# A change to a kernel

A Trainium2 kernel in raw Bass. Each change is traced through the code before it is run; then its result is given, and at the end why.

## The inputs

From the reference program:

~~~python
kernel_name = 'mk_flamingo_gated_d4_seqx_r4_87e1f9'
~~~

The reference program's inputs, by name, type and shape:

~~~text
x: float32 [2, 1024, 256]
ctx_1024: float32 [2, 77, 256]
mask_1x1xSxS2_ik0: int32 [1, 1, 1024, 77]
g_xattn: float32 [4]
g_ffn: float32 [4]
L0_xattn_Wq: float32 [256, 256]
L0_xattn_bq: float32 [256]
L0_xattn_Wk: float32 [256, 256]
L0_xattn_bk: float32 [256]
L0_xattn_Wv: float32 [256, 256]
L0_xattn_bv: float32 [256]
L0_xattn_Wo: float32 [256, 256]
L0_xattn_bo: float32 [256]
L0_ffn_gate_w: float32 [16, 256]
L0_ffn_Wg: float32 [16, 512, 256]
L0_ffn_Wu: float32 [16, 512, 256]
L0_ffn_Wd: float32 [16, 256, 512]
L0_ffn_Ws_g: float32 [512, 256]
L0_ffn_Ws_u: float32 [512, 256]
L0_ffn_Ws_d: float32 [256, 512]
L1_xattn_Wq: float32 [64, 256]
L1_xattn_bq: float32 [64]
L1_xattn_Wk: float32 [64, 256]
L1_xattn_bk: float32 [64]
L1_xattn_Wv: float32 [256, 256]
L1_xattn_bv: float32 [256]
L1_ffn_w1: float32 [1024, 256]
L1_ffn_conv_w: float32 [1024, 1, 3]
L1_ffn_conv_b: float32 [1024]
L1_ffn_w2: float32 [256, 1024]
L2_xattn_W: float32 [256, 256]
L2_xattn_b: float32 [256]
L2_ffn_w_up: float32 [1024, 256]
L2_ffn_w_down: float32 [256, 1024]
L3_xattn_w_q: float32 [256, 256]
L3_xattn_w_k: float32 [256, 256]
L3_xattn_w_v: float32 [256, 256]
L3_xattn_w_o: float32 [256, 256]
L3_ffn_wg: float32 [8, 256]
L3_ffn_w1: float32 [8, 512, 256]
L3_ffn_w3: float32 [8, 512, 256]
L3_ffn_w2: float32 [8, 256, 512]
~~~

## The kernel

This version passes the check below. Parts that the changes do not touch are left out, as marked.

~~~python
from contextlib import ExitStack
import numpy as np
import concourse.bass as bass
from concourse import mybir
F32 = mybir.dt.float32
F32R = mybir.dt.float32r
BF16 = mybir.dt.bfloat16
I32 = mybir.dt.int32
U32 = mybir.dt.uint32
ALU = mybir.AluOpType
ACT = mybir.ActivationFunctionType
AX = mybir.AxisListType
P = 128
B, S, D = 2, 1024, 256
NT = B * S // P
TB = S // P
KT = D // P
L = 77
H, HD = 16, 16
CHUNKS = -(-H * L // P)
LN_EPS = 1e-5
# ... lines 22 to 24 left out
class Steps:
    def __init__(self, sem, base=0):
        self.sem, self.base, self.n = sem, base, 0
    def did(self, ins):
        self.n += 1
        return ins.then_inc(self.sem, 1)
    def last(self):
        return self.base + self.n
class Core:
    pass
def sbuf(nc, ctx, name, shape, dt=F32):
    _used[name] = _used.get(name, 0) + 1
    name = f"{name}_{_used[name]}"
    return ctx.enter_context(nc.sbuf_tensor(name, shape, dt))
def semaphores(nc, ctx, prefix, names):
    made = [ctx.enter_context(nc.semaphore(prefix + n)) for n in names.split()]
    _made.extend(made)
    return made
def lasting_semaphores(nc, ctx, prefix, names):
    return [ctx.enter_context(nc.semaphore(prefix + n)) for n in names.split()]
def clear_semaphores(nc):
    with nc.Block() as block:
        @block.gpsimd
        def _(pool):
# ... lines 49 to 55 stand in the diff
    K.ident = sbuf(nc, ctx, "ident", [P, P])
    K.identb = sbuf(nc, ctx, "identb", [P, P], BF16)
    K.zeros = sbuf(nc, ctx, "zeros", [P, D])
    K.ones = sbuf(nc, ctx, "ones", [P, P])
    K.head8 = sbuf(nc, ctx, "head8", [P, 8])
    K.headmask = sbuf(nc, ctx, "headmask", [P, 4])
    K.own = sbuf(nc, ctx, "own", [P, CHUNKS * 3])
    K.npow = sbuf(nc, ctx, "npow", [P, NT])
    K.hpow = sbuf(nc, ctx, "hpow", [P, NT])
    K.gate = sbuf(nc, ctx, "gates", [P, 2, 4])
    K.ctx_nat = sbuf(nc, ctx, "ctx_nat", [L, B, D])
    K.ctxT = sbuf(nc, ctx, "ctxT", [P, KT, B * L])
    K.ctxR = sbuf(nc, ctx, "ctxR", [P, KT, B, 3 * L])
# ... lines 69 to 84 stand in the diff
            pool.memset(K.own[:, :], 1.0).then_inc(s_const, 1)
            pool.memset(K.head8[:, :], HD ** -0.5).then_inc(s_const, 1)
            pool.memset(K.ones[:, :], 1.0).then_inc(s_const, 1)
            pool.memset(K.npow[:, :], -0.5).then_inc(s_const, 1)
            pool.memset(K.hpow[:, :], 0.5).then_inc(s_const, 1)
            pool.memset(K.zeros[:, :], 0.0).then_inc(s_const, 1)
# ... lines 91 to 95 left out
            for c in range(CHUNKS):
                own = K.own[:, 3 * c:3 * c + 3]
# ... lines 98 to 101 left out
            pool.affine_select(out=K.head8[:, :], in_=K.head8[:, :], compare_op=ALU.is_ge, fill=0.0,
                               base=HD - 1, pattern=[[HD, 8]], channel_multiplier=-1).then_inc(s_const, 1)
            for c in range(CHUNKS):
                own = K.own[:, 3 * c:3 * c + 3]
                pool.affine_select(out=own, in_=own, compare_op=ALU.is_ge, fill=0.0,
                                   base=L - 1 - c * P + min(c * P // L, H - 3) * L,
                                   pattern=[[L, 3]], channel_multiplier=-1).then_inc(s_const, 1)
# ... lines 109 to 115 stand in the diff
                                     K.ctx_nat[:, b, k * P:(k + 1) * P], K.ident[0:L, 0:L])
            m.then_inc(s_tr, 1)
        @block.scalar
        def _(act):
            act.wait_ge(s_ctx, 32)
            act.activation(K.gate[:, :, :], K.gate[:, :, :], ACT.Tanh).then_inc(s_dve, 1)
        @block.vector
        def _(dve):
            dve.wait_ge(s_const, 8)
            dve.tensor_copy(K.identb[:, :], K.ident[:, :]).then_inc(s_dve, 1)
            dve.wait_ge(s_tr, 1)
            dve.tensor_copy(K.ctxT[:, :, :].rearrange("p k c -> p (k c)"), K.ps[:, 0, 0:KT * B * L]).then_inc(s_dve, 1)
# ... lines 128 to 132 left out
class Weights:
    def __init__(self, nc, ctx, ins):
        self.nc, self.ctx, self.ins, self.loads = nc, ctx, ins, []
# ... lines 136 to 139 left out
    def rows(self, name):
        src = self.ins[name].rearrange("(k p) o -> p k o", p=P)
        return self.add(name, list(src.shape), src)
    def experts(self, name):
        src = self.ins[name].rearrange("e (k p) o -> p e k o", p=P)
# ... lines 145 to 148 left out
    def same(self, name):
        return self.add(name, list(self.ins[name].shape), self.ins[name])
    def repeated(self, name, n=P):
        return self.add(name, [n, self.ins[name].shape[0]], self.ins[name].partition_broadcast(n))
class Norm:
    def __init__(self, nc, ctx, K, tag, loads, ternary=False, to_dram=None, prefetch=(), banks=range(8),
                 loaded=None):
        self.K, self.loads, self.ternary, self.to_dram, self.prefetch = K, loads, ternary, to_dram, prefetch
        self.banks = banks
        self.have_stats, K.have_stats = K.have_stats, True
        self.s_stat, self.s_vec, self.s_pow, self.rows, self.s_tr, self.turned, self.s_out, self.loaded = semaphores(
            nc, ctx, tag, "stat vec pow rows tr turned out weights")
        self.all_loaded = 16 * len(loads)
        if loaded is not None:
            self.loaded, self.all_loaded = loaded
# ... lines 164 to 166 left out
        K, nv, st, s_vec = self.K, self.K.nv, self.K.st, self.s_vec
# ... lines 168 to 185 left out
        scale = nv[:, 7, :]
# ... lines 187 to 202 left out
    def gpsimd(self, pool):
        nv = self.K.nv
        pool.wait_ge(self.s_vec, 7)
        pool.tensor_tensor(nv[:, 7, :], nv[:, 6, :], self.K.npow[:, :], ALU.pow).then_inc(self.s_pow, 1)
        if self.ternary:
            pool.wait_ge(self.s_vec, 10)
            pool.tensor_tensor(nv[:, 9, :], nv[:, 8, :], self.K.hpow[:, :], ALU.pow).then_inc(self.s_pow, 1)
    def sync(self, sp):
        for dst, src in self.loads:
            sp.dma_start(dst, src).then_inc(self.loaded, 16)
        for dst, src, sem in self.prefetch:
# ... lines 214 to 222 left out
    def tensor(self, pe):
        K = self.K
        for t in range(NT):
# ... lines 226 to 232 left out
            if t % 2:
                m.then_inc(self.s_tr, 1)
    def scalar(self, act):
        K = self.K
        for u in range(NT // 2):
# ... lines 238 to 252 stand in the diff
        vblk = sbuf(nc, c, tag + "vblk", [P, B, NC, 3, HV])
        qT = sbuf(nc, c, tag + "qT", [P, KT, S])
        sm = sbuf(nc, c, tag + "sm", [P, 2, H * L])
        pr = sbuf(nc, c, tag + "pr", [P, 2, H * L])
        pT = sbuf(nc, c, tag + "pT", [P, 2, NC, P])
        mx = sbuf(nc, c, tag + "mx", [P, 2, H])
        rden = sbuf(nc, c, tag + "rden", [P, 2, H])
        on = sbuf(nc, c, tag + "on", [P, 2, D])
        oT = sbuf(nc, c, tag + "oT", [P, D])
        if bo is not None:
            gbo = sbuf(nc, c, tag + "gbo", [P, D])
            bvb = sbuf(nc, c, tag + "bvb", [P, KT, P])
# ... lines 265 to 306 stand in the diff
                                      start=True, stop=(mask is None), skip_group_check=True)
                    if mask is not None:
                        for g in range(4):
                            m = pe.matmul(ps[:, g, 0:G4].rearrange("p (h k) -> p h k", h=4), K.identb[:, :],
# ... lines 311 to 378 stand in the diff
                        act.activation(kT[:, ct, :], ps[:, 4, ct * 256:ct * 256 + B * L], ACT.Copy).then_inc(s_kt, 1)
# ... lines 380 to 508 stand in the diff
    with ExitStack() as c:
        kp = sbuf(nc, c, tag + "kp", [QK, B * L])
        v = sbuf(nc, c, tag + "v", [L, B, D])
# ... lines 512 to 514 left out
        s_kv, s_kvb, s_a, s_ab, s_ps, s_z, s_y, s_x = semaphores(nc, c, tag, "kv kvb a ab s_ps z y x")
        gate = K.gate[:, 0, layer:layer + 1]
        groups = B * S // 512
# ... lines 518 to 545 left out
                def scores(g):
                    b = g * 512 // S
                    if g >= 2:
                        pe.wait_ge(s_z, g - 1)
                    for k in range(KT):
                        m = pe.matmul(ps[0:L, 4 + g % 2, :], a[:, k, b * L:(b + 1) * L],
                                      K.xnT[:, k, g * 512:(g + 1) * 512], start=(k == 0), stop=(k == KT - 1))
                    m.then_inc(s_ps, 1)
# ... lines 554 to 599 left out
    ps = K.ps
# ... lines 601 to 604 left out
        sm = sbuf(nc, c, tag + "sm", [P, 2, 4, L])
        pr = sbuf(nc, c, tag + "pr", [P, 2, 4, L])
        pT = sbuf(nc, c, tag + "pT", [L, 2, 512])
        vec = sbuf(nc, c, tag + "vec", [P, 2, 4, 4])
        s_e, s_eb, s_a, s_ab, s_ps, s_mx, s_sh, s_p, s_sum, s_c, s_tp, s_tb, s_y, s_x = semaphores(
            nc, c, tag, "e eb a ab s_ps mx sh p sum c tp tb y x")
        gate = K.gate[:, 0, layer:layer + 1]
        groups = B * S // 512
# ... lines 613 to 695 left out
                def front(g):
                    dve.wait_ge(s_ps, g + 1)
                    sc = ps[:, g % 2, 0:4 * L].rearrange("p (i k) -> p i k", i=4)
                    dve.tensor_reduce(vec[:, g % 2, 0, :], sc, AX.X, ALU.max).then_inc(s_mx, 1)
                    dve.wait_ge(s_mx, g + 1)
                    if g >= 2:
                        dve.wait_ge(s_p, g - 1)
                    dve.tensor_tensor(sm[:, g % 2, :, :], sc, vec[:, g % 2, 0, :].unsqueeze(2).broadcast_to([P, 4, L]),
                                      ALU.subtract).then_inc(s_sh, 1)
# ... lines 705 to 735 left out
def bitnet_ffn(nc, ctx, K, tag, norm, layer, w1, w2, cw, cbias):
    F = 1024
    FT = F // P
    ps = K.ps
# ... lines 740 to 748 left out
        vec = sbuf(nc, c, tag + "vec", [P, 8, NT])
        wv = sbuf(nc, c, tag + "wv", [P, 4, 2])
# ... lines 751 to 758 left out
        qT = sbuf(nc, c, tag + "qT", [P, 2, F], BF16)
        part = sbuf(nc, c, tag + "part", [P, 2, 32])
# ... lines 761 to 764 left out
        gate = K.gate[:, 1, layer:layer + 1]
# ... lines 766 to 818 left out
                    def turn(i):
                        if i >= 2:
                            pe.wait_ge(qf_sb, b * TB + i - 1)
                        for f in range(FT):
                            m = pe.transpose(ps[:, TURNED[i % 2] + f // 4, (f % 4) * P:(f % 4 + 1) * P],
                                             act_s[:, f, i * P:(i + 1) * P], K.ident[:, :])
                        m.then_inc(t_ps, 1)
# ... lines 826 to 962 left out
                    def residual(i):
                        dve.wait_ge(y_ps, b * TB + i + 1)
                        xt = K.x[:, b * TB + i, :]
                        dve.scalar_tensor_tensor(xt, ps[:, 7, 0:D], tv[:, 4, i:i + 1], xt, ALU.mult,
                                                 ALU.add).then_inc(x_done, 1)
                        dve.wait_ge(x_done, b * TB + i + 2)
                        dve.bn_stats(K.st[:, b * TB + i, :], xt)
# ... lines 970 to 983 left out
def ternary_ffn(nc, ctx, K, tag, norm, layer, wu, wd):
    F = 1024
# ... lines 986 to 988 left out
    ps = K.ps
# ... lines 990 to 993 left out
        wv = sbuf(nc, c, tag + "wv", [P, 4, 2])
# ... lines 995 to 1001 left out
        vec = sbuf(nc, c, tag + "vec", [P, 5, 4])
        part = sbuf(nc, c, tag + "part", [P, 2, 32])
        (s_part,) = semaphores(nc, c, tag, "part")
        s_set, s_sum, x_hi, x_lo, u_ps, h_sb, h_hi, h_lo, h_sq, q_step, q_ps, vstep, rms, y_ps, x_done = semaphores(
            nc, c, tag, "set sum x_hi x_lo u_ps h_sb h_hi h_lo h_sq q_step q_ps vstep rms y_ps xd")
        gate = K.gate[:, 1, layer:layer + 1]
# ... lines 1008 to 1127 left out
def expert_choice_ffn(nc, ctx, K, tag, norm, layer, gw, sg, su, sd, wg_d, wu_d, wd_d, xn_dram, acc_dram):
    E, F = 16, 512
# ... lines 1130 to 1133 left out
    ps = K.ps
# ... lines 1135 to 1139 left out
        sc = sbuf(nc, c, tag + "sc", [P, TB, B, E])
        vec = sbuf(nc, c, tag + "vec", [P, 3, NT])
# ... lines 1142 to 1164 left out
        gate = K.gate[:, 1, layer:layer + 1]
# ... lines 1166 to 1396 left out
def top2_ffn(nc, ctx, K, tag, norm, layer, gw, w1, w3, w2, n_weights, xn_dram, acc_dram, out):
    E, F, TOP = 8, 512, 2
    FT = F // P
    ps = K.ps
# ... lines 1401 to 1403 left out
    gate = K.gate[:, 1, layer:layer + 1]
    with ExitStack() as c:
# ... lines 1406 to 1569 left out
        with ExitStack() as r:
# ... lines 1571 to 1580 left out
            with nc.Block() as block:
# ... lines 1582 to 1616 left out
                    def turn(k):
                        pe.wait_ge(xt_sb, k + 1)
                        for p in range(2):
                            pe.wait_ge(x_in[p], 16 * k + 16)
                            for n in range(KT):
                                m = pe.transpose(ps[:, X_BANK, (p * KT + n) * P:(p * KT + n + 1) * P],
                                                 xs[p][:, n * P:(n + 1) * P], K.ident[:, :])
                        m.then_inc(xt_ps, 1)
# ... lines 1625 to 1673 left out
                def _(dve):
# ... lines 1675 to 1700 left out
                    dve.sem_inc(xt_sb, 1)
                    copy_turned(0)
                    with dve.Fori(0, NPAIR - 1) as k:
                        pair(k, False)
                    pair(NPAIR - 1, True)
# ... lines 1706 to 1712 stand in the diff
        K.rows_given = lasting_semaphores(nc, ctx, "rows_given", "0 1")
        early = Weights(nc, ctx, ins)
        wq2, wk2, wv2 = early.same("L1_xattn_Wq"), early.rows("L1_xattn_Wk"), early.rows("L1_xattn_Wv")
        bq2, bk2, bv2 = early.same("L1_xattn_bq"), early.same("L1_xattn_bk"), early.repeated("L1_xattn_bv", 1)
        wT4, wn4, bc4 = early.rows("L2_xattn_W"), early.rows("L2_xattn_Wn"), early.same("L2_xattn_b")
        w6 = [early.rows("L3_xattn_w_" + n) for n in "qkvo"]
        (early_in,) = lasting_semaphores(nc, ctx, "early_", "in")
        all_early = (early_in, 16 * len(early.loads))
# ... lines 1721 to 1734 stand in the diff
            gw, sg, su, sd = (w.rows("L0_ffn_" + n) for n in ("gate_w", "Ws_g", "Ws_u", "Ws_d"))
            xn_dram = nc.dram_tensor("xn_rows_1", (B * S, D), F32, kind="Internal").ap()
            acc_dram = nc.dram_tensor("acc_rows_1", (B * S, D), F32, kind="Internal").ap()
# ... lines 1738 to 1755 left out
        with ExitStack() as sub:
# ... lines 1757 to 1760 left out
            ternary_ffn(nc, sub, K, "f5_", norm, 2, wu, wd)
        late = Weights(nc, ctx, ins)
        w1, w3 = (late.experts("L3_ffn_" + n) for n in ("w1", "w3"))
# ... lines 1764 to 1772 stand in the diff
            gw = w.rows("L3_ffn_wg")
            w2 = down.experts("L3_ffn_w2")
            xn_dram = nc.dram_tensor("xn_rows_7", (B * S, D), F32, kind="Internal").ap()
            acc_dram = nc.dram_tensor("acc_rows_7", (B * S + P, D), F32, kind="Internal").ap()
            norm = Norm(nc, sub, K, "n7_", w.loads, banks=range(4, 8),
                        prefetch=[(dst, src, K.experts_in) for dst, src in down.loads])
# ... lines 1779 to 1812 left out
~~~

## The check

Each version is built for the chip and then run in the instruction-level simulator with its race detector on. The run must end, and the outputs must be finite and agree with the reference within bounds. A version can fail by a data race, a semaphore race, a deadlock, NaN or inf, wrong values, a read of memory that it has not written, or a refusal by the build. The simulator fills memory that was never written with NaN and refuses most reads of bytes that still belong to an earlier tile.

## Change 1, to the kernel above

~~~diff
--- before.py
+++ after.py
@@ -49,7 +49,7 @@
             for sem in _made:
                 pool.sem_clear(sem)
     _made.clear()
-def load_and_constants(nc, ctx, K, ins):
+def constants(nc, ctx, K):
     K.ps = ctx.enter_context(nc.psum_tensor("ps", [P, 8, 512], F32))
     K.x = sbuf(nc, ctx, "x_sb", [P, NT, D])
     K.xn = sbuf(nc, ctx, "xn_sb", [P, NT, D])
@@ -69,16 +69,26 @@
     K.st = sbuf(nc, ctx, "bn_st", [P, NT, 6])
     K.nv = sbuf(nc, ctx, "norm_vec", [P, 10, NT])
     K.have_stats = False
-    K.x_in = semaphores(nc, ctx, "x_in", "0 1")
+    K.x_in = semaphores(nc, ctx, "x_in", "0 1 2 3")
+def load(nc, ctx, K, ins, first, second, rest):
     s_const, s_ctx, s_tr, s_dve = semaphores(nc, ctx, "load_", "const ctx tr dve")
     with nc.Block() as block:
         @block.sync
         def _(sp):
+            def quarter(q):
+                b, h = q // 2, q % 2
+                sp.dma_start(K.x[:, 4 * q:4 * q + 4, :],
+                             ins["x"][b, h * 512:(h + 1) * 512].rearrange("(t p) d -> p t d", p=P)).then_inc(K.x_in[q], 16)
             sp.dma_start(K.ctx_nat[:, :, :], ins["ctx_1024"].rearrange("b k d -> k b d")).then_inc(s_ctx, 16)
+            quarter(0)
+            for loads, sem in (first, second):
+                for dst, src in loads:
+                    sp.dma_start(dst, src).then_inc(sem, 16)
+            for q in range(1, 4):
+                quarter(q)
             sp.dma_start(K.gate[:, :, :], ins["gates"].partition_broadcast(P)).then_inc(s_ctx, 16)
-            for b in range(B):
-                sp.dma_start(K.x[:, b * TB:(b + 1) * TB, :],
-                             ins["x"][b].rearrange("(t p) d -> p t d", p=P)).then_inc(K.x_in[b], 16)
+            for dst, src in rest[0]:
+                sp.dma_start(dst, src).then_inc(rest[1], 16)
         @block.gpsimd
         def _(pool):
             pool.memset(K.ident[:, :], 0.0).then_inc(s_const, 1)
@@ -109,7 +119,7 @@
         @block.tensor
         def _(pe):
             pe.wait_ge(s_const, 8)
-            pe.wait_ge(s_ctx, 32)
+            pe.wait_ge(s_ctx, 16)
             for b in range(B):
                 for k in range(KT):
                     m = pe.transpose(K.ps[:, 0, (k * B + b) * L:(k * B + b + 1) * L],
@@ -238,15 +248,59 @@
             act.wait_ge(self.s_tr, u + 1)
             act.activation(K.xnT[:, :, 2 * u * P:(2 * u + 2) * P],
                            K.ps[:, self.bank(u), :].rearrange("p (k c) -> p k c", k=KT), ACT.Copy).then_inc(self.turned, 1)
-def multihead(nc, ctx, K, tag, norm, layer, wq, wk, wv, wo, bq=None, bk=None, bvc=None, bo=None, mask=None):
+class Rows:
+    def __init__(self, nc, ctx, K, tag, groups):
+        self.K, self.groups = K, groups
+        self.s_vec, self.s_pow, self.s_shift, self.by_dve, self.by_act = semaphores(
+            nc, ctx, tag, "vec pow shift by_dve by_act")
+    def moments(self, dve, g):
+        nv, st = self.K.nv, self.K.st
+        lo, hi = self.groups[g]
+        t = slice(lo, hi)
+        v = Steps(self.s_vec, 7 * g)
+        v.did(dve.tensor_tensor(nv[:, 0, t], st[:, t, 1], st[:, t, 4], ALU.add))
+        v.did(dve.tensor_tensor(nv[:, 1, t], st[:, t, 1], st[:, t, 4], ALU.subtract))
+        v.did(dve.tensor_tensor(nv[:, 2, t], st[:, t, 2], st[:, t, 5], ALU.add))
+        dve.wait_ge(self.s_vec, v.last())
+        v.did(dve.tensor_scalar(nv[:, 3, t], nv[:, 0, t], 0.5, None, ALU.mult))
+        v.did(dve.tensor_tensor(nv[:, 4, t], nv[:, 1, t], nv[:, 1, t], ALU.mult))
+        dve.wait_ge(self.s_vec, v.last())
+        v.did(dve.scalar_tensor_tensor(nv[:, 5, t], nv[:, 4, t], D / 4.0, nv[:, 2, t], ALU.mult, ALU.add))
+        dve.wait_ge(self.s_vec, v.last())
+        v.did(dve.tensor_scalar(nv[:, 6, t], nv[:, 5, t], 1.0 / D, LN_EPS, ALU.mult, ALU.add))
+    def root(self, pool, g):
+        nv = self.K.nv
+        lo, hi = self.groups[g]
+        pool.wait_ge(self.s_vec, 7 * g + 7)
+        pool.tensor_tensor(nv[:, 7, lo:hi], nv[:, 6, lo:hi], self.K.npow[:, lo:hi], ALU.pow).then_inc(self.s_pow, 1)
+    def shift(self, dve, g):
+        nv = self.K.nv
+        lo, hi = self.groups[g]
+        dve.wait_ge(self.s_pow, g + 1)
+        dve.scalar_tensor_tensor(nv[:, 8, lo:hi], nv[:, 3, lo:hi], -1.0, nv[:, 7, lo:hi], ALU.mult,
+                                 ALU.mult).then_inc(self.s_shift, 1)
+    def on_dve(self, dve, lo, hi):
+        K, nv = self.K, self.K.nv
+        with dve.Fori(lo, hi) as t:
+            dve.tensor_scalar(K.xn[:, t, :], K.x[:, t, :], nv[:, 3, bass.ds(t, 1)], nv[:, 7, bass.ds(t, 1)],
+                              ALU.subtract, ALU.mult).then_inc(self.by_dve, 1)
+    def on_act(self, act, lo, hi):
+        K, nv = self.K, self.K.nv
+        with act.Fori(lo, hi) as t:
+            act.activation(K.xn[:, t, :], K.x[:, t, :], ACT.Identity, bias=nv[:, 8, bass.ds(t, 1)],
+                           scale=nv[:, 7, bass.ds(t, 1)]).then_inc(self.by_act, 1)
+def multihead(nc, ctx, K, tag, layer, wq, wk, wv, wo, k_in, q_in, rest_in, bq=None, bk=None, bvc=None, bo=None,
+              mask=None, first=False, prefetch=()):
     NC = -(-H * L // P)
     HV = HD + 1
-    first = [min(c * P // L, H - 3) for c in range(NC)]
+    head0 = [min(c * P // L, H - 3) for c in range(NC)]
     rows = [min(P, H * L - c * P) for c in range(NC)]
     G4 = 4 * L
     RG = 64
     rounds = [(0, 4), (4, 8), (8, NC)]
     ps = K.ps
+    groups = [(4 * g, 4 * g + 4) for g in range(4)] if first else [(0, 4), (4, NT)]
+    norm = Rows(nc, ctx, K, tag + "n_", groups)
     with ExitStack() as c:
         kT = sbuf(nc, c, tag + "kT", [P, KT, B * L])
         kblk = sbuf(nc, c, tag + "kblk", [P, B, KT, G4])
@@ -265,42 +319,55 @@
         if mask is not None:
             mi = sbuf(nc, c, tag + "mi", [P, TB, L], I32)
             mb = sbuf(nc, c, tag + "mb", [P, TB, L], BF16)
-        (s_mask, s_kv, s_kt, s_vc, s_set, s_bvb, s_bo, s_bias, q_ps, q_sb, s_ready, s_used, sh_step, p_in, p_ready,
-         pt_ps, pt_sb, o_ready, n_step, o_used, on_ready, oT_ps, oT_sb, y_ready, x_done) = semaphores(
-            nc, ctx, tag, "mask kv kt vc set bvb bo bias q_ps q_sb s_ready s_used sh_step p_in p_ready "
-            "pt_ps pt_sb o_ready n_step o_used on_ready oT_ps oT_sb y_ready x_done")
+        (s_mask, s_stat, s_kv, s_kt, s_tr, s_turned, s_kblk, s_vc, s_vblk, s_bvb, s_bo, s_gbo, s_bias, q_ps, q_sb,
+         s_ready, s_used, sh_step, p_in, p_ready, pt_ps, pt_sb, o_ready, n_step, on_ready, oT_ps, oT_sb, y_ready,
+         x_done) = semaphores(
+            nc, ctx, tag, "mask stat kv kt tr turned kblk vc vblk bvb bo gbo bias q_ps q_sb "
+            "s_ready s_used sh_step p_in p_ready pt_ps pt_sb o_ready n_step on_ready oT_ps oT_sb y_ready x_done")
         gate = K.gate[:, 0, layer:layer + 1]
-        SET = B * KT + 2 * B + (mask is not None)
+        KBLK = KT + (mask is not None)
         with nc.Block() as block:
             @block.sync
             def _(sp):
-                norm.sync(sp)
                 if mask is not None:
                     sp.dma_start(mi[:, :, :], mask.rearrange("(t p) k -> p t k", p=P)).then_inc(s_mask, 16)
+                for dst, src, sem in prefetch:
+                    sp.dma_start(dst, src).then_inc(sem, 16)
             @block.tensor
             def _(pe):
-                pe.wait_ge(norm.loaded, norm.all_loaded)
-                for ct in range(KT):
-                    for k in range(KT):
-                        m = pe.matmul(ps[:, 4, ct * 256:ct * 256 + B * L], wk[:, k, ct * P:(ct + 1) * P],
-                                      K.ctxT[:, k, :], start=(k == 0), stop=(k == KT - 1))
-                m.then_inc(s_kv, 1)
-                for b in range(B):
+                def turn_rows(u):
+                    for t in (2 * u, 2 * u + 1):
+                        if t < TB:
+                            pe.wait_ge(norm.by_dve, t + 1)
+                        else:
+                            pe.wait_ge(norm.by_act, t - TB + 1)
+                        if u >= 2:
+                            pe.wait_ge(s_turned, u - 1)
+                        for k in range(KT):
+                            m = pe.transpose(ps[:, 6 + u % 2, (2 * k + t % 2) * P:(2 * k + t % 2 + 1) * P],
+                                             K.xn[:, t, k * P:(k + 1) * P], K.ident[:, :])
+                    m.then_inc(s_tr, 1)
+                def queries(b, half, banks):
+                    pe.wait_ge(s_turned, 4 * b + 2 * half + 2)
+                    lo = b * S + half * 512
+                    for ct in range(KT):
+                        for k in range(KT):
+                            m = pe.matmul(ps[:, banks[ct], :], wq[:, k, ct * P:(ct + 1) * P],
+                                          K.xnT[:, k, lo:lo + 512], start=(k == 0), stop=(k == KT - 1))
+                        m.then_inc(q_ps, 1)
+                def values_of(b):
                     for part in range(NC):
                         lo = part * P % L
                         for k in range(KT):
                             m = pe.matmul(ps[:, 6 + b, part * 3 * HD:(part + 1) * 3 * HD], K.ctxR[:, k, b, lo:lo + P],
-                                          wv[:, k, first[part] * HD:(first[part] + 3) * HD],
+                                          wv[:, k, head0[part] * HD:(head0[part] + 3) * HD],
                                           start=(k == 0), stop=(k == KT - 1))
                     m.then_inc(s_vc, 1)
-                if bo is not None:
-                    pe.wait_ge(s_bvb, 1)
-                    for k in range(KT):
-                        m = pe.matmul(ps[:, 5, 0:D], bvb[:, k, :], wo[:, k, :], start=(k == 0), stop=(k == KT - 1))
-                    m.then_inc(s_bo, 1)
-                norm.tensor(pe)
-                def scores(b, i):
-                    pe.wait_ge(s_used, b * TB + i + 1)
+                def scores(n):
+                    b, i = n // TB, n % TB
+                    if n:
+                        pe.wait_ge(s_used, n)
+                    pe.wait_ge(q_sb, 4 * b + (2 if i < 4 else 4))
                     for g in range(4):
                         r = slice(g % 2 * RG, (g % 2 + 1) * RG)
                         m = pe.matmul(ps[:, g, 0:G4], qT[r, g // 2, i * P:(i + 1) * P], kblk[r, b, g // 2, :],
@@ -311,68 +378,115 @@
                                           mb[:, i, :].unsqueeze(1).broadcast_to([P, 4, L]),
                                           start=False, stop=True, skip_group_check=True)
                     m.then_inc(s_ready, 1)
-                def turn(b, i, which):
-                    pe.wait_ge(p_ready, b * TB + i + 1)
+                def turn(n, which):
+                    pe.wait_ge(p_ready, n + 1)
                     for r in which:
                         lo, hi = rounds[r]
-                        if r != 1:
-                            pe.wait_ge(pt_sb, b * 3 * TB + 3 * i + (r == 2) + 1)
+                        if r == 2:
+                            pe.wait_ge(pt_sb, 3 * n + 1)
+                        elif n:
+                            pe.wait_ge(pt_sb, 3 * n)
                         for part in range(lo, hi):
-                            n = rows[part]
-                            m = pe.transpose(ps[0:n, 4 + r % 2, (part - lo) * P:(part - lo + 1) * P],
-                                             pr[:, i % 2, part * P:part * P + n], K.ident[:, :])
+                            w = rows[part]
+                            m = pe.transpose(ps[0:w, 4 + r % 2, (part - lo) * P:(part - lo + 1) * P],
+                                             pr[:, n % 2, part * P:part * P + w], K.ident[:, :])
                         m.then_inc(pt_ps, 1)
-                def values(b, i):
-                    pe.wait_ge(o_used, b * TB + i + 1)
+                def values(n):
+                    if n:
+                        pe.wait_ge(on_ready, n)
                     for r, (lo, hi) in enumerate(rounds):
-                        pe.wait_ge(pt_sb, b * 3 * TB + 3 * i + r + 2)
+                        pe.wait_ge(pt_sb, 3 * n + r + 1)
                         for part in range(lo, hi):
-                            n, h = rows[part], first[part]
-                            m = pe.matmul(ps[:, 6, h * HV:(h + 3) * HV], pT[0:n, i % 2, part, :],
-                                          vblk[0:n, b, part, :, :].rearrange("p j c -> p (j c)"),
+                            w, h = rows[part], head0[part]
+                            m = pe.matmul(ps[:, 6, h * HV:(h + 3) * HV], pT[0:w, n % 2, part, :],
+                                          vblk[0:w, n // TB, part, :, :].rearrange("p j c -> p (j c)"),
                                           start=(part == 0), stop=(part == NC - 1), skip_group_check=True)
                     m.then_inc(o_ready, 1)
-                def turn_heads(b, i):
-                    pe.wait_ge(on_ready, b * TB + i + 1)
-                    pe.wait_ge(x_done, b * TB + i + 1)
+                def turn_heads(n):
+                    pe.wait_ge(on_ready, n + 1)
+                    if n:
+                        pe.wait_ge(x_done, n)
                     for k in range(KT):
-                        m = pe.transpose(ps[:, 7, k * P:(k + 1) * P], on[:, i % 2, k * P:(k + 1) * P], K.ident[:, :])
+                        m = pe.transpose(ps[:, 7, k * P:(k + 1) * P], on[:, n % 2, k * P:(k + 1) * P], K.ident[:, :])
                     m.then_inc(oT_ps, 1)
-                def project(b, i):
-                    pe.wait_ge(oT_sb, b * TB + i + 1)
+                def project(n):
+                    pe.wait_ge(oT_sb, n + 1)
                     for k in range(KT):
                         m = pe.matmul(ps[:, 7, D:2 * D], oT[:, k * P:(k + 1) * P], wo[:, k, :],
                                       start=(k == 0), stop=(k == KT - 1))
                     m.then_inc(y_ready, 1)
-                pe.wait_ge(norm.turned, NT // 2)
-                for b in range(B):
-                    pe.wait_ge(x_done, b * TB + 1)
-                    for n in range(4):
-                        for k in range(KT):
-                            m = pe.matmul(ps[:, n, :], wq[:, k, (n // 2) * P:(n // 2 + 1) * P],
-                                          K.xnT[:, k, b * S + (n % 2) * 512:b * S + (n % 2 + 1) * 512],
-                                          start=(k == 0), stop=(k == KT - 1))
-                        m.then_inc(q_ps, 1)
-                    pe.wait_ge(q_sb, b * 4 + 4)
-                    pe.wait_ge(s_set, SET)
-                    pe.wait_ge(s_used, b * TB + 1)
-                    scores(b, 0)
-                    scores(b, 1)
-                    for i in range(TB):
-                        if i + 2 < TB:
-                            scores(b, i + 2)
-                        turn(b, i, (0, 1))
-                        if i:
-                            turn_heads(b, i - 1)
-                        turn(b, i, (2,))
-                        values(b, i)
-                        if i:
-                            project(b, i - 1)
-                    turn_heads(b, TB - 1)
-                    project(b, TB - 1)
+                pe.wait_ge(*k_in)
+                for ct in range(KT):
+                    for k in range(KT):
+                        m = pe.matmul(ps[:, 4, ct * 256:ct * 256 + B * L], wk[:, k, ct * P:(ct + 1) * P],
+                                      K.ctxT[:, k, :], start=(k == 0), stop=(k == KT - 1))
+                m.then_inc(s_kv, 1)
+                turn_rows(0)
+                turn_rows(1)
+                pe.wait_ge(*q_in)
+                queries(0, 0, (0, 1))
+                turn_rows(2)
+                turn_rows(3)
+                pe.wait_ge(s_kblk, KBLK)
+                scores(0)
+                pe.wait_ge(s_kt, KT)
+                queries(0, 1, (4, 5))
+                for u in range(4, 8):
+                    turn_rows(u)
+                pe.wait_ge(*rest_in)
+                pe.wait_ge(s_turned, 8)
+                values_of(0)
+                scores(1)
+                values_of(1)
+                if bo is not None:
+                    pe.wait_ge(s_bvb, 1)
+                    pe.wait_ge(q_sb, 4)
+                    for k in range(KT):
+                        m = pe.matmul(ps[:, 5, 0:D], bvb[:, k, :], wo[:, k, :], start=(k == 0), stop=(k == KT - 1))
+                    m.then_inc(s_bo, 1)
+                    pe.wait_ge(s_gbo, 1)
+                pe.wait_ge(q_sb, 4)
+                for n in range(NT):
+                    if n == TB - 2:
+                        pe.wait_ge(s_used, n + 2)
+                        queries(1, 0, (0, 1))
+                        queries(1, 1, (2, 3))
+                    elif n + 2 < NT:
+                        scores(n + 2)
+                    turn(n, (0, 1))
+                    if n:
+                        turn_heads(n - 1)
+                    else:
+                        pe.wait_ge(s_vblk, 2 * B)
+                    turn(n, (2,))
+                    values(n)
+                    if n:
+                        project(n - 1)
+                    if n == TB - 2:
+                        pe.wait_ge(s_kblk, KBLK + KT)
+                        pe.wait_ge(q_sb, 8)
+                        scores(n + 2)
+                turn_heads(NT - 1)
+                project(NT - 1)
             @block.scalar
             def _(act):
-                act.wait_ge(norm.loaded, norm.all_loaded)
+                def copy_rows(u):
+                    act.wait_ge(s_tr, u + 1)
+                    act.activation(K.xnT[:, :, 2 * u * P:(2 * u + 2) * P],
+                                   ps[:, 6 + u % 2, :].rearrange("p (k c) -> p k c", k=KT), ACT.Copy).then_inc(s_turned, 1)
+                def copy_queries(b, half, banks):
+                    for ct in range(KT):
+                        act.wait_ge(q_ps, 4 * b + 2 * half + ct + 1)
+                        dst = qT[:, ct, half * 512:(half + 1) * 512]
+                        if bq is None:
+                            act.activation(dst, ps[:, banks[ct], :], ACT.Copy).then_inc(q_sb, 1)
+                        else:
+                            act.activation(dst, ps[:, banks[ct], :], ACT.Identity, bias=bq[:, ct:ct + 1]).then_inc(q_sb, 1)
+                def exps(n):
+                    act.wait_ge(p_in, n + 1)
+                    if n >= 2:
+                        act.wait_ge(pt_ps, 3 * (n - 1))
+                    act.activation(pr[:, n % 2, :], sm[:, n % 2, :], ACT.Exp).then_inc(p_ready, 1)
                 act.wait_ge(s_kv, 1)
                 for ct in range(KT):
                     if bk is None:
@@ -380,129 +494,146 @@
                     else:
                         act.activation(kT[:, ct, :], ps[:, 4, ct * 256:ct * 256 + B * L], ACT.Identity,
                                        bias=bk[:, ct:ct + 1]).then_inc(s_kt, 1)
-                norm.scalar(act)
-                def exps(b, i):
-                    act.wait_ge(p_in, b * TB + i + 1)
-                    if i >= 2:
-                        act.wait_ge(pt_ps, b * 3 * TB + 3 * (i - 1))
-                    act.activation(pr[:, i % 2, :], sm[:, i % 2, :], ACT.Exp).then_inc(p_ready, 1)
-                for b in range(B):
-                    act.wait_ge(x_done, b * TB + 1)
-                    for n in range(4):
-                        act.wait_ge(q_ps, b * 4 + n + 1)
-                        dst = qT[:, n // 2, (n % 2) * 512:(n % 2 + 1) * 512]
-                        if bq is None:
-                            act.activation(dst, ps[:, n, :], ACT.Copy).then_inc(q_sb, 1)
+                copy_rows(0)
+                copy_rows(1)
+                if bq is not None:
+                    act.wait_ge(*q_in)
+                copy_queries(0, 0, (0, 1))
+                copy_rows(2)
+                copy_rows(3)
+                act.wait_ge(norm.s_shift, len(groups) - (2 if first else 1))
+                norm.on_act(act, TB, NT)
+                copy_queries(0, 1, (4, 5))
+                exps(0)
+                for u in range(4, 8):
+                    copy_rows(u)
+                for n in range(NT):
+                    if n + 1 < NT:
+                        exps(n + 1)
+                    if n == TB - 2:
+                        copy_queries(1, 0, (0, 1))
+                        copy_queries(1, 1, (2, 3))
+                    for r, (lo, hi) in enumerate(rounds):
+                        if n and r == 2:
+                            act.wait_ge(oT_ps, n)
+                            act.activation(oT[:, :], ps[:, 7, 0:D], ACT.Copy).then_inc(oT_sb, 1)
+                        act.wait_ge(pt_ps, 3 * n + r + 1)
+                        if n >= 2 and r == 0:
+                            act.wait_ge(o_ready, n - 1)
+                        if r < 2:
+                            act.activation(pT[:, n % 2, lo:hi, :].rearrange("p a b -> p (a b)"),
+                                           ps[:, 4 + r, :], ACT.Copy).then_inc(pt_sb, 1)
                         else:
-                            act.activation(dst, ps[:, n, :], ACT.Identity,
-                                           bias=bq[:, n // 2:n // 2 + 1]).then_inc(q_sb, 1)
-                    exps(b, 0)
-                    for i in range(TB):
-                        if i + 1 < TB:
-                            exps(b, i + 1)
-                        for r, (lo, hi) in enumerate(rounds):
-                            if i and r == 2:
-                                act.wait_ge(oT_ps, b * TB + i)
-                                act.activation(oT[:, :], ps[:, 7, 0:D], ACT.Copy).then_inc(oT_sb, 1)
-                            act.wait_ge(pt_ps, b * 3 * TB + 3 * i + r + 1)
-                            if i >= 2 and r == 0:
-                                act.wait_ge(o_ready, b * TB + i - 1)
-                            if r < 2:
-                                act.activation(pT[:, i % 2, lo:hi, :].rearrange("p a b -> p (a b)"),
-                                               ps[:, 4 + r, :], ACT.Copy).then_inc(pt_sb, 1)
-                            else:
-                                act.activation(pT[:, i % 2, lo, :], ps[:, 4, 0:P], ACT.Copy)
-                                act.activation(pT[0:rows[-1], i % 2, lo + 1, :], ps[0:rows[-1], 4, P:2 * P],
-                                               ACT.Copy).then_inc(pt_sb, 1)
-                    act.wait_ge(oT_ps, b * TB + TB)
-                    act.activation(oT[:, :], ps[:, 7, 0:D], ACT.Copy).then_inc(oT_sb, 1)
+                            act.activation(pT[:, n % 2, lo, :], ps[:, 4, 0:P], ACT.Copy)
+                            act.activation(pT[0:rows[-1], n % 2, lo + 1, :], ps[0:rows[-1], 4, P:2 * P],
+                                           ACT.Copy).then_inc(pt_sb, 1)
+                act.wait_ge(oT_ps, NT)
+                act.activation(oT[:, :], ps[:, 7, 0:D], ACT.Copy).then_inc(oT_sb, 1)
             @block.gpsimd
             def _(pool):
-                norm.gpsimd(pool)
-                if bo is not None:
-                    pool.wait_ge(s_bias, 2)
-                    pool.wait_ge(s_set, SET)
-                    pool.wait_ge(norm.rows, NT)
-                    pool.tensor_tensor(K.x[:, :, :], K.x[:, :, :],
-                                       gbo[:, :].unsqueeze(1).broadcast_to([P, NT, D]), ALU.add).then_inc(s_bias, 1)
+                for g in range(len(groups)):
+                    norm.root(pool, g)
             @block.vector
             def _(dve):
-                norm.vector(dve)
-                dve.wait_ge(norm.loaded, norm.all_loaded)
-                s = Steps(s_set)
-                if bo is not None:
-                    dve.tensor_copy(bvb[:, :, :], bvc[:, :].unsqueeze(2).broadcast_to([P, KT, P])).then_inc(s_bvb, 1)
-                dve.wait_ge(s_kt, KT)
-                dve.sem_inc(x_done, 1)
-                for b in range(B):
+                def keys(b):
                     for ct in range(KT):
-                        s.did(dve.tensor_tensor(
-                            kblk[:, b, ct, :].rearrange("p (h k) -> p h k", h=4),
-                            kT[:, ct, b * L:(b + 1) * L].unsqueeze(1).broadcast_to([P, 4, L]),
-                            K.headmask[:, :].unsqueeze(2).broadcast_to([P, 4, L]), ALU.mult))
+                        dve.tensor_tensor(kblk[:, b, ct, :].rearrange("p (h k) -> p h k", h=4),
+                                          kT[:, ct, b * L:(b + 1) * L].unsqueeze(1).broadcast_to([P, 4, L]),
+                                          K.headmask[:, :].unsqueeze(2).broadcast_to([P, 4, L]), ALU.mult).then_inc(s_kblk, 1)
+                def value_blocks(b):
+                    dve.tensor_copy(vblk[:, b, :, :, HD].rearrange("p c j -> p (c j)"), K.own[:, :]).then_inc(s_vblk, 1)
+                    dve.wait_ge(s_vc, b + 1)
+                    dve.tensor_tensor(vblk[:, b, :, :, 0:HD].rearrange("p c j d -> p (c j) d"),
+                                      ps[:, 6 + b, 0:NC * 3 * HD].rearrange("p (c d) -> p c d", d=HD),
+                                      K.own[:, :].unsqueeze(2).broadcast_to([P, NC * 3, HD]), ALU.mult).then_inc(s_vblk, 1)
+                def front(n):
+                    dve.wait_ge(s_ready, n + 1)
+                    if n >= 2:
+                        dve.wait_ge(p_ready, n - 1)
+                    sc = ps[:, 0:4, 0:G4].rearrange("p g (h k) -> p g h k", h=4)
+                    smt = sm[:, n % 2, :].rearrange("p (g h k) -> p g h k", g=4, h=4)
+                    mxt = mx[:, n % 2, :].rearrange("p (g h) -> p g h", g=4)
+                    dve.tensor_reduce(mxt, sc, AX.X, ALU.max).then_inc(sh_step, 1)
+                    dve.wait_ge(sh_step, n + 1)
+                    dve.tensor_tensor(smt, sc, mxt.unsqueeze(3).broadcast_to([P, 4, 4, L]),
+                                      ALU.subtract).then_inc(p_in, 1)
+                    dve.wait_ge(p_in, n + 1)
+                    dve.sem_inc(s_used, 1)
+                def normalise(n):
+                    o = ps[:, 6, 0:H * HV].rearrange("p (h c) -> p h c", h=H)
+                    dve.wait_ge(o_ready, n + 1)
+                    dve.reciprocal(rden[:, n % 2, :], o[:, :, HD]).then_inc(n_step, 1)
+                    dve.wait_ge(n_step, n + 1)
+                    if n >= 2:
+                        dve.wait_ge(oT_ps, n - 1)
+                    dve.tensor_tensor(on[:, n % 2, :].rearrange("p (h c) -> p h c", h=H), o[:, :, 0:HD],
+                                      rden[:, n % 2, :].unsqueeze(2).broadcast_to([P, H, HD]),
+                                      ALU.mult).then_inc(on_ready, 1)
+                def add_bias(n):
+                    dve.tensor_tensor(K.x[:, n, :], K.x[:, n, :], gbo[:, :], ALU.add).then_inc(s_bias, 1)
+                def residual(n):
+                    dve.wait_ge(y_ready, n + 1)
+                    if bo is not None:
+                        dve.wait_ge(s_bias, n + 1)
+                    xt = K.x[:, n, :]
+                    dve.scalar_tensor_tensor(xt, ps[:, 7, D:2 * D], gate, xt, ALU.mult, ALU.add).then_inc(x_done, 1)
+                    dve.wait_ge(x_done, n + 1)
+                    dve.bn_stats(K.st[:, n, :], xt)
+                if first:
+                    for g in range(4):
+                        dve.wait_ge(K.x_in[g], 16)
+                        with dve.Fori(4 * g, 4 * g + 4) as t:
+                            dve.bn_stats(K.st[:, t, :], K.x[:, t, :]).then_inc(s_stat, 1)
+                        dve.wait_ge(s_stat, 4 * g + 4)
+                        norm.moments(dve, g)
+                        if g:
+                            dve.wait_ge(norm.s_pow, g)
+                            if g < 3:
+                                norm.on_dve(dve, 4 * g - 4, 4 * g)
+                            else:
+                                norm.shift(dve, 2)
+                        if g == 1:
+                            dve.wait_ge(s_kt, KT)
+                            keys(0)
+                    norm.shift(dve, 3)
+                else:
+                    norm.moments(dve, 0)
+                    norm.moments(dve, 1)
+                    dve.wait_ge(norm.s_pow, 1)
+                    norm.on_dve(dve, 0, 4)
+                    dve.wait_ge(s_kt, KT)
+                    keys(0)
+                    norm.shift(dve, 1)
+                    norm.on_dve(dve, 4, TB)
                 if mask is not None:
                     dve.wait_ge(s_mask, 16)
-                    s.did(dve.tensor_scalar(mb[:, :, :], mi[:, :, :], 0, -3e38, ALU.is_equal, ALU.mult))
-                for b in range(B):
-                    dve.wait_ge(s_vc, b + 1)
-                    s.did(dve.tensor_tensor(vblk[:, b, :, :, 0:HD].rearrange("p c j d -> p (c j) d"),
-                                            ps[:, 6 + b, 0:NC * 3 * HD].rearrange("p (c d) -> p c d", d=HD),
-                                            K.own[:, :].unsqueeze(2).broadcast_to([P, NC * 3, HD]), ALU.mult))
-                    s.did(dve.tensor_copy(vblk[:, b, :, :, HD].rearrange("p c j -> p (c j)"), K.own[:, :]))
+                    dve.tensor_scalar(mb[:, :, :], mi[:, :, :], 0, -3e38, ALU.is_equal, ALU.mult).then_inc(s_kblk, 1)
+                front(0)
+                if bo is not None:
+                    dve.wait_ge(*rest_in)
+                    dve.tensor_copy(bvb[:, :, :], bvc[:, :].unsqueeze(2).broadcast_to([P, KT, P])).then_inc(s_bvb, 1)
+                value_blocks(0)
+                front(1)
+                keys(1)
+                value_blocks(1)
                 if bo is not None:
                     dve.wait_ge(s_bo, 1)
-                    dve.tensor_tensor(gbo[:, :], ps[:, 5, 0:D], bo[:, :], ALU.add).then_inc(s_bias, 1)
-                    dve.wait_ge(s_bias, 1)
-                    dve.tensor_scalar(gbo[:, :], gbo[:, :], gate, None, ALU.mult).then_inc(s_bias, 1)
-                dve.wait_ge(s_set, s.last())
-                assert s.last() == SET
-                dve.wait_ge(norm.rows, NT)
-                for free in (s_used, pt_sb, o_used):
-                    dve.sem_inc(free, 1)
-                def front(b, i):
-                    dve.wait_ge(s_ready, b * TB + i + 1)
-                    if i >= 2:
-                        dve.wait_ge(p_ready, b * TB + i - 1)
-                    sc = ps[:, 0:4, 0:G4].rearrange("p g (h k) -> p g h k", h=4)
-                    smt = sm[:, i % 2, :].rearrange("p (g h k) -> p g h k", g=4, h=4)
-                    mxt = mx[:, i % 2, :].rearrange("p (g h) -> p g h", g=4)
-                    dve.tensor_reduce(mxt, sc, AX.X, ALU.max).then_inc(sh_step, 1)
-                    dve.wait_ge(sh_step, b * TB + i + 1)
-                    dve.tensor_tensor(smt, sc, mxt.unsqueeze(3).broadcast_to([P, 4, 4, L]),
-                                      ALU.subtract).then_inc(p_in, 1)
-                    dve.wait_ge(p_in, b * TB + i + 1)
-                    dve.sem_inc(s_used, 1)
-                def normalise(b, i):
-                    o = ps[:, 6, 0:H * HV].rearrange("p (h c) -> p h c", h=H)
-                    dve.wait_ge(o_ready, b * TB + i + 1)
-                    dve.reciprocal(rden[:, i % 2, :], o[:, :, HD]).then_inc(n_step, 1)
-                    dve.wait_ge(n_step, b * TB + i + 1)
-                    if i >= 2:
-                        dve.wait_ge(oT_ps, b * TB + i - 1)
-                    dve.tensor_tensor(on[:, i % 2, :].rearrange("p (h c) -> p h c", h=H), o[:, :, 0:HD],
-                                      rden[:, i % 2, :].unsqueeze(2).broadcast_to([P, H, HD]),
-                                      ALU.mult).then_inc(on_ready, 1)
-                    dve.wait_ge(on_ready, b * TB + i + 1)
-                    dve.sem_inc(o_used, 1)
-                def residual(b, i):
-                    dve.wait_ge(y_ready, b * TB + i + 1)
+                    dve.tensor_tensor(gbo[:, :], ps[:, 5, 0:D], bo[:, :], ALU.add).then_inc(s_gbo, 1)
+                    dve.wait_ge(s_gbo, 1)
+                    dve.tensor_scalar(gbo[:, :], gbo[:, :], gate, None, ALU.mult).then_inc(s_gbo, 1)
+                    dve.wait_ge(s_gbo, 2)
+                    dve.wait_ge(norm.by_act, TB)
+                for n in range(NT):
+                    if n + 2 < NT and n != TB - 2:
+                        front(n + 2)
                     if bo is not None:
-                        dve.wait_ge(s_bias, 3)
-                    xt = K.x[:, b * TB + i, :]
-                    dve.scalar_tensor_tensor(xt, ps[:, 7, D:2 * D], gate, xt, ALU.mult, ALU.add).then_inc(x_done, 1)
-                    dve.wait_ge(x_done, b * TB + i + 2)
-                    dve.bn_stats(K.st[:, b * TB + i, :], xt)
-                for b in range(B):
-                    dve.wait_ge(x_done, b * TB + 1)
-                    front(b, 0)
-                    front(b, 1)
-                    for i in range(TB):
-                        if i + 2 < TB:
-                            front(b, i + 2)
-                        normalise(b, i)
-                        if i:
-                            residual(b, i - 1)
-                    residual(b, TB - 1)
+                        add_bias(n)
+                    normalise(n)
+                    if n:
+                        residual(n - 1)
+                    if n == TB - 2:
+                        front(n + 2)
+                residual(NT - 1)
 def sigmoid_attention(nc, ctx, K, tag, norm, layer, wqn, wk, wv, bq, bk, bv):
     QK = 64
     ps = K.ps
@@ -1706,7 +1837,7 @@
 def flamingo(nc, ins, out):
     K = Core()
     with ExitStack() as ctx:
-        load_and_constants(nc, ctx, K, ins)
+        constants(nc, ctx, K)
         K.row_gathered = lasting_semaphores(nc, ctx, "row_gathered", "0 1")
         K.row_scattered = lasting_semaphores(nc, ctx, "row_scattered", "0 1")
         K.rows_taken = lasting_semaphores(nc, ctx, "rows_taken", "0 1")
@@ -1721,14 +1852,18 @@
         def transposed_rows(sub):
             K.xnT = sbuf(nc, sub, "xnT_sb", [P, KT, B * S])
         with ExitStack() as sub:
-            w = Weights(nc, sub, ins)
             transposed_rows(sub)
-            wq, wk, wv, wo = (w.rows("L0_xattn_W" + n) for n in "qkvo")
-            bq, bk = w.same("L0_xattn_bq"), w.same("L0_xattn_bk")
-            bv, bo = w.same("L0_xattn_bv"), w.repeated("L0_xattn_bo")
-            norm = Norm(nc, sub, K, "n0_", w.loads, banks=range(4),
-                        prefetch=[(dst, src, early_in) for dst, src in early.loads])
-            multihead(nc, sub, K, "a0_", norm, 0, wq, wk, wv, wo, bq, bk, bv, bo, mask=ins["mask_1x1xSxS2_ik0"])
+            k_in, q_in, rest_in = semaphores(nc, sub, "w0_", "k q rest")
+            keys, queries, rest = (Weights(nc, sub, ins) for _ in range(3))
+            wk, bk = keys.rows("L0_xattn_Wk"), keys.same("L0_xattn_bk")
+            wq, bq = queries.rows("L0_xattn_Wq"), queries.same("L0_xattn_bq")
+            wv, wo = rest.rows("L0_xattn_Wv"), rest.rows("L0_xattn_Wo")
+            bv, bo = rest.same("L0_xattn_bv"), rest.repeated("L0_xattn_bo")
+            load(nc, ctx, K, ins, (keys.loads, k_in), (queries.loads, q_in), (rest.loads, rest_in))
+            multihead(nc, sub, K, "a0_", 0, wq, wk, wv, wo, (k_in, 32), (q_in, 32), (rest_in, 64), bq, bk, bv, bo,
+                      mask=ins["mask_1x1xSxS2_ik0"], first=True,
+                      prefetch=[(dst, src, early_in) for dst, src in early.loads])
+        K.have_stats = True
         with ExitStack() as sub:
             w = Weights(nc, sub, ins)
             transposed_rows(sub)
@@ -1764,9 +1899,8 @@
         (K.experts_in,) = semaphores(nc, ctx, "experts_", "in")
         with ExitStack() as sub:
             transposed_rows(sub)
-            norm = Norm(nc, sub, K, "n6_", [], banks=range(4), loaded=all_early,
-                        prefetch=[(dst, src, K.experts_in) for dst, src in late.loads])
-            multihead(nc, sub, K, "a6_", norm, 3, *w6)
+            multihead(nc, sub, K, "a6_", 3, *w6, all_early, all_early, all_early,
+                      prefetch=[(dst, src, K.experts_in) for dst, src in late.loads])
         with ExitStack() as sub:
             w, down = Weights(nc, sub, ins), Weights(nc, sub, ins)
             transposed_rows(sub)
~~~

### Trace

1. Hunks in order.
 - `load_and_constants` splits into `constants` and `load`. `K.x_in` grows to four semaphores. The SP queue order becomes ctx, quarter 0, key weights, query weights, quarters 1 to 3, gates, rest.
 - PE in the load block now waits `s_ctx` 16, where it waited 32.
 - New `Rows` uses `nv` rows 0 to 8, `xn`, and semaphores vec, pow, shift, by_dve, by_act.
 - `multihead` is rewritten around n = 0..15. PSUM: banks 0-3 scores and queries, 4-5 keys, late queries, `bvb` product and turned probabilities, 6-7 turned rows, values, output and heads.
 - `flamingo` gains `k_in`, `q_in`, `rest_in` and the new call arguments; a6 passes `all_early` three times.

2. Load block, semaphores. `K.x_in[q]` has one DMA each, and DVE waits 16 on each. `k_in` gets Wk and bk, 32. `q_in` gets Wq and bq, 32. `rest_in` gets wv, wo, bv, bo, 64. Each wait asks for the full total, so completion order among its DMAs does not matter.

3. Load block, `s_ctx`. Two DMAs add to it: `ins["ctx_1024"]...then_inc(s_ctx, 16)` first on the queue, and `ins["gates"].partition_broadcast(P)).then_inc(s_ctx, 16)` after the quarters. ACT waits 32, which is the total. PE waits `pe.wait_ge(s_ctx, 16)` and then transposes `K.ctx_nat`. Can 16 be reached without the whole of ctx?
 SP waits for nothing between the two DMAs; quarters and weights are only issued. The Trainium skill's DMA page says completion is not FIFO per issuing engine, and that with two DMAs in flight on one semaphore a wait for the first 16 can pass through the second's increments. The gates DMA can therefore supply part or all of the 16 while `ctx_nat` is still landing. PE has only `s_const` 8 besides, which is about constants. The old 32 needed both; nothing replaces that. This stays open as a finding: a wait that different increments can meet.

4. `Rows`, first=True. Group g waits `x_in[g]`, does four `bn_stats`, waits `s_stat` 4g+4, then `moments` with base 7g: 3, 5, 6 and 7 steps, each dependency waited. Pool waits 7g+7. At g=1 DVE waits `s_pow` 1 and does tiles 0-3; g=2 does 4-7; g=3 waits 3 and calls `shift(2)`; `shift(3)` follows. `s_shift` totals 2, and ACT waits 4-2 = 2. First=False: shift(1) covers tiles 4-15, ACT waits 2-1 = 1, and `shift(1)` has waited `s_pow` 2 before `on_dve(4, TB)`. Both cases supply `nv[:, 8]` and `nv[:, 7]` before use.

5. Prologue on PE. Keys go to bank 4, ACT copies them, `s_kt` reaches 2. `turn_rows(0)` and (1) use banks 6, 7; `turn_rows(2)` waits `s_turned` 1, (3) waits 2. `queries(0,0)` needs `s_turned` 2. `scores(0)` writes banks 0-3: `s_kblk` 3 comes from two `keys(0)` products plus the mask, and `q_sb` 2 means banks 0, 1 are drained. `queries(0,1,(4,5))` waits `s_kt` 2, so bank 4 is free.
 A circular wait? ACT: rows 2, 3, `on_act`, late queries, `exps(0)`. `exps(0)` needs `front(0)`, which needs `scores(0)`, issued by PE before the late queries. PE's `turn_rows(6)` waits `s_turned` 5, given by ACT after `exps(0)`. No cycle.

6. Values and bias. `values_of(0)` writes bank 6 after `s_turned` 8. `scores(1)` waits `s_used` 1. DVE runs `front(0)`, `bvb`, `value_blocks(0)`, `front(1)`, `keys(1)`, `value_blocks(1)`, matching PE's order. The bias product uses bank 5 after `q_sb` 4; PE waits `s_gbo` 1 before turning into bank 5. `values(0)` writes bank 6 only after `s_vblk` 4, so the DVE reads of banks 6 and 7 have ended.

7. Main loop, n=0: `scores(2)` needs `s_used` 2; round 2 needs `pt_sb` 1; `values(0)` needs `pt_sb` 1, 2, 3. n=1: rounds 0, 1 wait `pt_sb` 3, `turn_heads(0)` bank 7, `values(1)` waits `on_ready` 1, `project(0)` waits `oT_sb` 1. n=3: `turn_heads(2)` waits `x_done` 2. The removed free-token increments are replaced by `if n` guards with counts one lower.

8. Batch switch, n=6: PE waits `s_used` 8, writes queries to banks 0-3 with `s_turned` 8; ACT runs `exps(7)` and then copies, `q_sb` 8. The `qT` readers, scores 0-7, precede those matmuls on PE. DVE skips `front(8)` until after `residual(5)`, which needs `project(5)`, issued before `scores(8)`. `scores(8)` waits `s_kblk` 5 and `q_sb` 8. At n=7 `scores(9)` waits `s_used` 9, from `front(8)`. It proceeds. Last: `turn_heads(15)` waits `x_done` 15, `project(15)` waits `oT_sb` 16.

9. Reuse of buffers. `pr`: `exps(n)` waits `pt_ps` 3(n-1). `pT`: `o_ready` n-1. `on`: `oT_ps` n-1. `K.x` changed by `add_bias` after `norm.by_act` 8; in a6 `residual` follows PE's `by_act` waits through `y_ready`. `oT`: the next turn waits `x_done`, hence the projection that read it. `bk` and `bq` are ordered through `s_kv` and `q_in`.

10. Operands and space: pool `tensor_tensor` touches SBUF only, and at most one PSUM tensor input is used in each DVE instruction. No buffer grows noticeably. Where `_made` is cleared lies in left-out lines.

11. Weighing. The attention rewrite closes everywhere traced. The one fault is the PE wait of 16 on `s_ctx`, which the unordered gates DMA can also meet; the detector should name it as a semaphore race at the first block, ahead of any value effect. The doubt is whether the checker treats DMAs of one queue as finishing in order. The forecast is a failure by semaphore race.

Verdict before the run: it fails with a semaphore race (chance of passing: 23 in 100).

### Result

The version failed with a semaphore race.

~~~text
SemaphoreRace: SP (I-61) increments semaphore 117:load_ctx from 16 to 32 and is not ordered after PE (I-106)'s wait for it >= 16, which can be met by SP (I-52) (incremented it to 16) and also by this update: on hardware the wait may pass after either.
~~~

## Trying a fix

Step 3 found this: I-52 and the update from 16 to 32 are the ctx and gates DMAs on `s_ctx` (117), and I-106 is PE's wait for 16. A repair can count the two apart, leaving gates late in the queue.

~~~diff
--- before.py
+++ after.py
@@ -72,5 +72,5 @@
     K.x_in = semaphores(nc, ctx, "x_in", "0 1 2 3")
 def load(nc, ctx, K, ins, first, second, rest):
-    s_const, s_ctx, s_tr, s_dve = semaphores(nc, ctx, "load_", "const ctx tr dve")
+    s_const, s_ctx, s_gate, s_tr, s_dve = semaphores(nc, ctx, "load_", "const ctx gate tr dve")
     with nc.Block() as block:
         @block.sync
@@ -87,5 +87,5 @@
             for q in range(1, 4):
                 quarter(q)
-            sp.dma_start(K.gate[:, :, :], ins["gates"].partition_broadcast(P)).then_inc(s_ctx, 16)
+            sp.dma_start(K.gate[:, :, :], ins["gates"].partition_broadcast(P)).then_inc(s_gate, 16)
             for dst, src in rest[0]:
                 sp.dma_start(dst, src).then_inc(rest[1], 16)
@@ -128,5 +128,5 @@
         @block.scalar
         def _(act):
-            act.wait_ge(s_ctx, 32)
+            act.wait_ge(s_gate, 16)
             act.activation(K.gate[:, :, :], K.gate[:, :, :], ACT.Tanh).then_inc(s_dve, 1)
         @block.vector
~~~

PE's 16 on `s_ctx` can now come only from the context load, and ACT's 16 on `s_gate` only from the gates, so each wait has one source and each tile is covered. ACT reads no context, so it needs no other wait. The cost is one semaphore, likely within the total. The main risk is a fault in the rewritten attention that the first block hid, or a left-out line that uses `s_ctx`; the retraced counts favour a pass. Chance of passing: 82 in 100.

The patched version passed the check.

The run confirms that the race is gone and that the rest of the kernel, the rewritten attention included, passes in the simulator; nothing was run on a chip. The patch cures the fault: each of the two waits now counts one DMA. It keeps PE's early start and the gates' late place in the queue, and costs one semaphore. That this fits was only a likelihood in the forecast; the build has now accepted it.

## Why change 1 failed

The deciding rule is in the Trainium skill's DMA page: completion is not FIFO per issuing engine, and two DMAs in flight on one semaphore can fill each other's count. By that page the 77 partitions of `ctx_nat` give k = 11, so 5 increments come at once and 11 as data lands; early increments of the gates could complete the 16 while `ctx_nat` is partly stale (not run). A chip can therefore be harmed. Before the change, PE's wait for 32, the sum of both DMAs, protected the transposes.

The trace in hindsight. Step 3 decided it, and its finding holds; only its "or all" goes too far for a chip. By the same page an engine's increment lands only after that engine's earlier writes, so all 16 increments of the gates would mean that `ctx_nat` had landed. A part of them, added to increments of the context load, is enough for the fault. Step 11's doubt, whether the checker takes DMAs of one queue as finishing in order, is settled: it does not. Steps 4 to 9 found the rewritten `multihead` sound; the patched version keeps those lines and passes, which supports them in the simulator only. Step 10 left the place of the semaphore clearing open because it lies in left-out lines, and nothing rested on it.

To carry over. Where a wait asks for less than the total of the DMAs that share its semaphore, each increment that it does not count must be ordered after the wait, or after the increments that it counts. Place in the queue does not give that order. Where the order is missing, add it or give the awaited DMA its own semaphore.
